# A change to a kernel

A Trainium2 kernel in raw Bass. Each change is traced through the code before it is run; then its result is given, and at the end why.

## The inputs

From the reference program:

~~~python
kernel_name = 'mk_adaln_ffn_d1_seqx_r4_23ee62'
~~~

The reference program's inputs, by name, type and shape:

~~~text
x: float32 [2, 1024, 256]
cond_256: float32 [2, 64]
L0_cond_q_right: float32 [4, 64]
L0_cond_spectral_gate: float32 [1, 1, 1, 64]
L0_ffn_Wr: float32 [8, 256]
L0_ffn_W1: float32 [8, 256, 1024]
L0_ffn_b1: float32 [8, 1024]
L0_ffn_W2: float32 [8, 1024, 256]
L0_ffn_b2: float32 [8, 256]
~~~

## The kernel

This version passes the check below.

~~~python
from contextlib import ExitStack
import numpy as np
import concourse.bass as bass
from concourse import mybir
F32 = mybir.dt.float32
F32R = mybir.dt.float32r
ALU = mybir.AluOpType
ACT = mybir.ActivationFunctionType
AX = mybir.AxisListType
P = 128
EPS = 1e-8
def rotation_terms():
    w, x, y, z = range(4)
    B = [[(w, 1), (x, 1), (y, 1), (z, 1)],
         [(x, -1), (w, 1), (z, -1), (y, 1)],
         [(y, -1), (z, 1), (w, 1), (x, -1)],
         [(z, -1), (y, -1), (x, 1), (w, 1)]]
    J = [[0, -1, -1, -1], [1, 0, -1, 1], [1, 1, 0, -1], [1, -1, 1, 0]]
    component = np.zeros((4, 4, 4), int)
    sign = np.zeros((4, 4, 4), np.float32)
    for o in range(4):
        for c in range(4):
            terms = [B[o][c]] + [(B[k][c][0], J[o][k] * B[k][c][1]) for k in range(4) if k != o]
            for t, (q, s) in enumerate(terms):
                component[o, c, t], sign[o, c, t] = q, s
    return component, sign
def adaln_ffn(nc, x, quat_rows, router_rows, W1, W2, b2, out):
    n_batch, n_seq, C = x.shape
    n_experts, _, F = W1.shape
    E7 = n_experts - 1
    LANES = C // 4
    BLOCK = 512
    N_BLOCKS = n_batch * n_seq // BLOCK
    LAST = N_BLOCKS - 1
    TT = BLOCK // P
    SQ = 32
    QUADS = P // SQ
    KC = C // P
    FT = F // P
    SLOTS = 4
    LAG = 2
    NE = n_experts
    N_QUAT = 4 + 16 + 1
    WARM_UP = 5
    CHUNK = 2 * P
    N_CHUNKS = F // CHUNK
    W2_TILES = 2
    assert C == KC * P == CHUNK and KC == 2 and FT == 2 * N_CHUNKS and N_CHUNKS == 4
    x_blocks = x.rearrange("a (b p j) c -> (a b) p j c", p=P, j=TT)
    x_squares = x.rearrange("a (b t n) (q c) -> (a b) q t n c", t=SQ, n=QUADS * TT, q=QUADS)
    out_blocks = out.rearrange("a (b p j) c -> (a b) p j c", p=P, j=TT)
    with ExitStack() as ctx:
        def sb(name, shape, dt=F32):
            return ctx.enter_context(nc.sbuf_tensor(name, shape, dt))
        def sem(name):
            return ctx.enter_context(nc.semaphore(name))
        ident = sb("ident", [P, P])
        lane_eye = sb("lane_eye", [P, SQ])
        quats = sb("quats", [P, KC * N_QUAT + 16])
        lane_quats = quats[:, 0:KC * N_QUAT].rearrange("p (k n) -> p k n", k=KC)
        left_terms = lane_quats[:, :, 0:4]
        right_terms = lane_quats[:, :, 4:20]
        gate = lane_quats[:, :, 20:21]
        signs = quats[:, KC * N_QUAT:]
        squares = sb("squares", [P, KC, 2 + 1 + 4 + 1])
        norms = sb("norms", [P, 2, KC])
        inv_norms = sb("inv_norms", [P, 2, KC])
        minus_half = sb("minus_half", [P, 2, KC])
        signed = sb("signed", [P, KC, 16])
        terms = sb("terms", [P, KC * 4, 4])
        M = sb("M", [P, KC, 4])
        gated = sb("gated", [P, KC, 4])
        inv_both = sb("inv_both", [P, KC])
        scaled = sb("scaled", [P, KC * 4])
        R = sb("R", [P, KC * 4, SQ])
        small_rows = sb("small_rows", [FT, C + P])
        wr_cols = sb("wr_cols", [P, KC, NE])
        b1_cols = sb("b1_cols", [P, FT])
        w1_raw = sb("w1_raw", [P, KC, F])
        b2_all = sb("b2_all", [P, C])
        w2 = sb("w2", [P, FT, C])
        w1_hi = sb("w1_hi", [P, KC, F], F32R)
        w1_lo = sb("w1_lo", [P, KC, F], F32R)
        wr_hi_lo = sb("wr_hi_lo", [P, KC, QUADS, SQ], F32R)
        w2_parts = sb("w2_parts", [P, FT, 2, C], F32R)
        x_in = sb("x_in", [P, TT, C])
        x_sq = sb("x_sq", [P, QUADS * TT, LANES])
        xT = sb("xT", [P, KC, BLOCK])
        xT_hi = [sb(f"xT_hi{i}", [P, KC, BLOCK], F32R) for i in range(2)]
        xT_lo = [sb(f"xT_lo{i}", [P, KC, BLOCK], F32R) for i in range(2)]
        h_all = sb("h_all", [P, SLOTS, BLOCK])
        h_hi = sb("h_hi", [P, SLOTS, BLOCK], F32R)
        h_lo = sb("h_lo", [P, SLOTS, BLOCK], F32R)
        logits_hi_lo = sb("logits_hi_lo", [P, TT, SQ])
        logits = sb("logits", [P, TT, NE])
        logit_max = sb("logit_max", [P, TT])
        shifted = sb("shifted", [P, TT, NE])
        e_const = sb("e_const", [P, 1])
        exps = sb("exps", [P, TT, NE])
        exp_sum = sb("exp_sum", [P, TT])
        inv_sum = sb("inv_sum", [P, TT])
        prob = sb("prob", [P, TT])
        rest = sb("rest", [P, TT, C])
        part = sb("part", [P, TT, C])
        y = sb("y", [P, TT, C])
        warm = sb("warm", [P, 1])
        acc = [ctx.enter_context(nc.psum_tensor(f"acc{j}", [P, 512], F32)) for j in range(TT)]
        acc_high = [bank[:, 0:C] for bank in acc]
        acc_low = [bank[:, C:2 * C] for bank in acc]
        pre = [ctx.enter_context(nc.psum_tensor(f"pre{i}", [P, 512], F32)) for i in range(2)]
        lT_bank = ctx.enter_context(nc.psum_tensor("lT_bank", [P, 512], F32))
        extra = ctx.enter_context(nc.psum_tensor("extra", [P, 512], F32))
        logitsT = lT_bank[:, :].rearrange("p (j s t) -> p j s t", j=TT, s=QUADS)
        xT_ps = acc[2:]
        wrT_ps = pre[1][:, 0:KC * NE].rearrange("p (k e) -> p k e", k=KC)
        b1_ps = pre[1][:, 32:32 + FT]
        wr_ps = pre[1][:, 64:64 + KC * NE].rearrange("p (k e) -> p k e", k=KC)
        fold_banks = [bank[:, :].rearrange("p (k f) -> p k f", k=KC) for bank in (acc[0], acc[1], lT_bank, extra)]
        q_loaded = sem("q_loaded")
        small_loaded = sem("small_loaded")
        first_x_loaded = [sem(f"first_x_loaded{i}") for i in range(2)]
        w1_loaded = [sem(f"w1_loaded{i}") for i in range(N_CHUNKS)]
        w2_loaded = [sem(f"w2_loaded{i}") for i in range(FT // W2_TILES)]
        b2_loaded = sem("b2_loaded")
        x_loaded = sem("x_loaded")
        x_sq_loaded = sem("x_sq_loaded")
        stored = sem("stored")
        warm_zeroed = sem("warm_zeroed")
        zeroed = sem("zeroed")
        ident_ready = sem("ident_ready")
        consts_ready = sem("consts_ready")
        wr_padded = sem("wr_padded")
        step = sem("step")
        norms_ready = sem("norms_ready")
        inv_norms_ready = sem("inv_norms_ready")
        R_ready = sem("R_ready")
        small_transposed = sem("small_transposed")
        small_copied = sem("small_copied")
        folded = sem("folded")
        wr_folded = sem("wr_folded")
        wr_hi_ready = sem("wr_hi_ready")
        wr_lo_ready = sem("wr_lo_ready")
        w1_hi_ready = sem("w1_hi_ready")
        w1_lo_ready = sem("w1_lo_ready")
        w2_hi_ready = sem("w2_hi_ready")
        w2_lo_ready = sem("w2_lo_ready")
        first_x_turned = sem("first_x_turned")
        x_turned = sem("x_turned")
        xT_hi_ready = sem("xT_hi_ready")
        xT_lo_ready = sem("xT_lo_ready")
        logitsT_done = sem("logitsT_done")
        logits_turned = sem("logits_turned")
        logits_summed = sem("logits_summed")
        max_ready = sem("max_ready")
        shifted_ready = sem("shifted_ready")
        exps_ready = sem("exps_ready")
        sum_ready = sem("sum_ready")
        inv_sum_ready = sem("inv_sum_ready")
        prob_ready = sem("prob_ready")
        rest_ready = sem("rest_ready")
        pre_done = sem("pre_done")
        h_hi_ready = sem("h_hi_ready")
        h_ready = sem("h_ready")
        h_lo_ready = sem("h_lo_ready")
        acc_done = sem("acc_done")
        tile_done = sem("tile_done")
        part_ready = sem("part_ready")
        y_ready = sem("y_ready")
        block = ctx.enter_context(nc.Block())
        def chunk(i):
            return slice(i * CHUNK, (i + 1) * CHUNK)
        def store(engine, j):
            engine.wait_ge(y_ready, TT * LAST + j + 1)
            engine.dma_start(out_blocks[LAST, :, j, :], y[:, j, :]).then_inc(stored, 16)
        @block.sync
        def _(sp):
            sp.dma_start(quats[:, :], quat_rows).then_inc(q_loaded, 16)
            for i in range(2):
                tiles = slice(i * TT // 2, (i + 1) * TT // 2)
                sp.dma_start(x_in[:, tiles, :], x_blocks[0, :, tiles, :]).then_inc(first_x_loaded[i], 16)
            w1_rows = W1[E7].rearrange("(p k) f -> p k f", p=P)
            for i in range(N_CHUNKS):
                sp.dma_start(w1_raw[:, :, chunk(i)], w1_rows[:, :, chunk(i)]).then_inc(w1_loaded[i], 16)
            w2_tiles = W2[E7].rearrange("(t p) c -> p t c", p=P)
            for i in range(FT // W2_TILES):
                tiles = slice(i * W2_TILES, (i + 1) * W2_TILES)
                sp.dma_start(w2[:, tiles, :], w2_tiles[:, tiles, :]).then_inc(w2_loaded[i], 16)
            def load_squares(b):
                for q in range(QUADS):
                    sp.dma_start(x_sq[q * SQ:(q + 1) * SQ, :, :], x_squares[b, q]).then_inc(x_sq_loaded, 16)
            load_squares(1)
            sp.dma_start(b2_all[:, :], b2[E7:E7 + 1, :].to_broadcast([P, C])).then_inc(b2_loaded, 16)
            for b in range(N_BLOCKS):
                if b > 0:
                    sp.wait_ge(y_ready, TT * b)
                    sp.dma_start(out_blocks[b - 1], y[:, :, :]).then_inc(stored, 16)
                if b + 2 < N_BLOCKS:
                    sp.wait_ge(x_turned, KC * (b + 1))
                    load_squares(b + 2)
                if b < LAST:
                    sp.wait_ge(rest_ready, TT * (b + 1))
                    sp.dma_start(x_in[:, :, :], x_blocks[b + 1]).then_inc(x_loaded, 16)
            for j in range(0, TT, 2):
                store(sp, j)
            sp.wait_ge(stored, 16 * (LAST + TT))
        @block.gpsimd
        def _(pool):
            nc.gpsimd.memset(ident[:, :], 0.0).then_inc(zeroed, 1)
            pool.wait_ge(zeroed, 1)
            nc.gpsimd.affine_select(out=ident[:, :], in_=ident[:, :], compare_op=ALU.not_equal, fill=1.0,
                                    base=0, pattern=[[-1, P]], channel_multiplier=1).then_inc(ident_ready, 1)
            nc.gpsimd.memset(minus_half[:, :, :], -0.5).then_inc(consts_ready, 1)
            nc.gpsimd.memset(e_const[:, :], float(np.e)).then_inc(consts_ready, 1)
            nc.gpsimd.memset(wr_hi_lo[:, :, :, :].bitcast(F32), 0.0).then_inc(wr_padded, 1)
            pool.wait_ge(consts_ready, 2)
            pool.wait_ge(norms_ready, 2)
            nc.gpsimd.tensor_tensor(inv_norms[:, :, :], norms[:, :, :], minus_half[:, :, :],
                                    ALU.pow).then_inc(inv_norms_ready, 1)
            for b in range(N_BLOCKS):
                pool.wait_ge(max_ready, b + 1)
                nc.gpsimd.tensor_tensor(shifted[:, :, :], logits[:, :, :],
                                        logit_max[:, :].unsqueeze(2).to_broadcast([P, TT, NE]),
                                        ALU.subtract).then_inc(shifted_ready, 1)
                pool.wait_ge(shifted_ready, b + 1)
                nc.gpsimd.tensor_tensor(exps[:, :, :], e_const[:, :].unsqueeze(2).to_broadcast([P, TT, NE]),
                                        shifted[:, :, :], ALU.pow).then_inc(exps_ready, 1)
        @block.scalar
        def _(act):
            act.dma_start(small_rows[:, :], router_rows).then_inc(small_loaded, 16)
            act.wait_ge(warm_zeroed, 1)
            nc.scalar.activation(warm[:, :], warm[:, :], ACT.Gelu)
            def split_x(b, k):
                if b == 0:
                    act.wait_ge(first_x_turned, k + 1)
                else:
                    act.wait_ge(x_turned, KC * (b - 1) + k + 1)
                nc.scalar.activation(xT_hi[b % 2][:, k, :], xT_ps[k][:, :] if b == 0 else xT[:, k, :],
                                     ACT.Copy).then_inc(xT_hi_ready, 1)
            def split_w1(i):
                act.wait_ge(folded, i + 1)
                nc.scalar.activation(w1_hi[:, :, chunk(i)], fold_banks[i], ACT.Copy).then_inc(w1_hi_ready, 1)
            def split_router():
                act.wait_ge(wr_folded, 1)
                act.wait_ge(wr_padded, 1)
                nc.scalar.activation(wr_hi_lo[:, :, :, 0:NE],
                                     wr_ps.unsqueeze(2).to_broadcast([P, KC, QUADS, NE]),
                                     ACT.Copy).then_inc(wr_hi_ready, 1)
            def gelu(b, f):
                act.wait_ge(pre_done, FT * b + f + 1)
                if f >= SLOTS:
                    act.wait_ge(acc_done, (FT - 1) * b + f + 1 - SLOTS)
                elif b > 0 and f == SLOTS - 1:
                    act.wait_ge(tile_done, TT * b)
                elif b > 0:
                    act.wait_ge(acc_done, (FT - 1) * (b - 1) + FT + f + 1 - SLOTS)
                s = f % SLOTS
                nc.scalar.activation(h_hi[:, s, :], pre[f % 2][:, :], ACT.Gelu,
                                     bias=b1_cols[:, f:f + 1]).then_inc(h_hi_ready, 1)
                nc.scalar.activation(h_all[:, s, :], pre[f % 2][:, :], ACT.Gelu,
                                     bias=b1_cols[:, f:f + 1]).then_inc(h_ready, 1)
            for k in range(KC):
                split_x(0, k)
            split_w1(0)
            split_w1(1)
            split_router()
            act.wait_ge(small_copied, 2)
            for b in range(N_BLOCKS):
                for f in range(FT):
                    gelu(b, f)
                    if b == 0 and f < 2:
                        split_w1(2 + f)
                    if f == 4 and b < LAST:
                        for k in range(KC):
                            split_x(b + 1, k)
            for j in range(1, TT, 2):
                store(act, j)
        @block.vector
        def _(dve):
            nc.vector.memset(warm[:, :], 0.0).then_inc(warm_zeroed, 1)
            nc.vector.memset(squares[:, :, :], EPS).then_inc(step, 1)
            dve.wait_ge(ident_ready, 1)
            nc.vector.tensor_reduce(lane_eye[:, :], ident[:, :].rearrange("p (o l) -> p l o", l=SQ),
                                    AX.X, ALU.add).then_inc(step, 1)
            dve.wait_ge(q_loaded, 16)
            dve.wait_ge(step, 2)
            nc.vector.tensor_tensor(squares[:, :, 0:2], left_terms[:, :, 0:2], left_terms[:, :, 0:2],
                                    ALU.mult).then_inc(step, 1)
            nc.vector.tensor_tensor(squares[:, :, 3:7], right_terms[:, :, ::4], right_terms[:, :, ::4],
                                    ALU.mult).then_inc(step, 1)
            nc.vector.tensor_tensor(signed[:, :, :], right_terms, signs.unsqueeze(1).to_broadcast([P, KC, 16]),
                                    ALU.mult).then_inc(step, 1)
            dve.wait_ge(step, 4)
            nc.vector.tensor_reduce(norms[:, 0, :], squares[:, :, 0:3], AX.X, ALU.add).then_inc(norms_ready, 1)
            nc.vector.tensor_reduce(norms[:, 1, :], squares[:, :, 3:8], AX.X, ALU.add).then_inc(norms_ready, 1)
            dve.wait_ge(step, 5)
            for k in range(KC):
                nc.vector.tensor_tensor(terms[:, 4 * k:4 * k + 4, :],
                                        signed[:, k, :].rearrange("p (c t) -> p c t", t=4),
                                        left_terms[:, k, :].unsqueeze(1).to_broadcast([P, 4, 4]),
                                        ALU.mult).then_inc(step, 1)
            dve.wait_ge(step, 7)
            nc.vector.tensor_reduce(M[:, :, :].rearrange("p k c -> p (k c)"), terms[:, :, :],
                                    AX.X, ALU.add).then_inc(step, 1)
            dve.wait_ge(step, 8)
            nc.vector.tensor_tensor(gated[:, :, :], M[:, :, :], gate.to_broadcast([P, KC, 4]),
                                    ALU.mult).then_inc(step, 1)
            dve.wait_ge(inv_norms_ready, 1)
            nc.vector.tensor_tensor(inv_both[:, :], inv_norms[:, 0, :], inv_norms[:, 1, :],
                                    ALU.mult).then_inc(step, 1)
            dve.wait_ge(step, 10)
            nc.vector.tensor_tensor(scaled[:, :].rearrange("p (k c) -> p k c", k=KC), gated[:, :, :],
                                    inv_both[:, :].unsqueeze(2).to_broadcast([P, KC, 4]),
                                    ALU.mult).then_inc(step, 1)
            dve.wait_ge(step, 11)
            nc.vector.tensor_tensor(R[:, :, :], lane_eye[:, :].unsqueeze(1).to_broadcast([P, KC * 4, SQ]),
                                    scaled[:, :].unsqueeze(2).to_broadcast([P, KC * 4, SQ]),
                                    ALU.mult).then_inc(R_ready, 1)
            dve.wait_ge(small_transposed, 1)
            nc.vector.tensor_copy(wr_cols[:, :, :], wrT_ps).then_inc(small_copied, 1)
            nc.vector.tensor_copy(b1_cols[:, :], b1_ps).then_inc(small_copied, 1)
            def split_x(b, k):
                dve.wait_ge(xT_hi_ready, KC * b + k + 1)
                nc.vector.tensor_tensor(xT_lo[b % 2][:, k, :], xT_ps[k][:, :] if b == 0 else xT[:, k, :],
                                        xT_hi[b % 2][:, k, :].bitcast(F32), ALU.subtract).then_inc(xT_lo_ready, 1)
            def split_w1(i):
                dve.wait_ge(w1_hi_ready, i + 1)
                nc.vector.tensor_tensor(w1_lo[:, :, chunk(i)], fold_banks[i], w1_hi[:, :, chunk(i)].bitcast(F32),
                                        ALU.subtract).then_inc(w1_lo_ready, 1)
            def split_router():
                dve.wait_ge(wr_hi_ready, 1)
                nc.vector.tensor_tensor(wr_hi_lo[:, :, :, NE:2 * NE],
                                        wr_ps.unsqueeze(2).to_broadcast([P, KC, QUADS, NE]),
                                        wr_hi_lo[:, :, :, 0:NE].bitcast(F32), ALU.subtract).then_inc(wr_lo_ready, 1)
            def split_w2(i):
                tiles = slice(i * W2_TILES, (i + 1) * W2_TILES)
                dve.wait_ge(w2_loaded[i], 16)
                nc.vector.tensor_copy(w2_parts[:, tiles, 0, :], w2[:, tiles, :]).then_inc(w2_hi_ready, 1)
                dve.wait_ge(w2_hi_ready, i + 1)
                nc.vector.tensor_tensor(w2_parts[:, tiles, 1, :], w2[:, tiles, :],
                                        w2_parts[:, tiles, 0, :].bitcast(F32), ALU.subtract).then_inc(w2_lo_ready, 1)
            def turn_x(b):
                dve.wait_ge(x_sq_loaded, 16 * QUADS * b)
                for k in range(KC):
                    nc.vector.transpose(xT[:, k, :].rearrange("p (j t s) -> p j s t", j=TT, s=QUADS),
                                        x_sq[:, :, k::KC].rearrange("p (s j) c -> p j s c", j=TT)
                                        ).then_inc(x_turned, 1)
            def low_hidden(b, f):
                s = f % SLOTS
                dve.wait_ge(h_ready, FT * b + f + 1)
                nc.vector.tensor_tensor(h_lo[:, s, :], h_all[:, s, :], h_hi[:, s, :].bitcast(F32),
                                        ALU.subtract).then_inc(h_lo_ready, 1)
            def logits_of(b):
                dve.wait_ge(logitsT_done, b + 1)
                for s in range(QUADS):
                    rows = slice(s * SQ, (s + 1) * SQ)
                    nc.vector.transpose(logits_hi_lo[rows, :, :], logitsT[rows, :, s, :]).then_inc(logits_turned, 1)
                dve.wait_ge(logits_turned, QUADS * (b + 1))
                nc.vector.tensor_reduce(logits[:, :, :],
                                        logits_hi_lo[:, :, 0:2 * NE].rearrange("p j (h e) -> p j e h", h=2),
                                        AX.X, ALU.add).then_inc(logits_summed, 1)
                dve.wait_ge(logits_summed, b + 1)
                nc.vector.tensor_reduce(logit_max[:, :], logits[:, :, :], AX.X, ALU.max).then_inc(max_ready, 1)
            def probability(b):
                dve.wait_ge(exps_ready, b + 1)
                nc.vector.tensor_reduce(exp_sum[:, :], exps[:, :, :], AX.X, ALU.add).then_inc(sum_ready, 1)
                dve.wait_ge(sum_ready, b + 1)
                nc.vector.reciprocal(inv_sum[:, :], exp_sum[:, :]).then_inc(inv_sum_ready, 1)
                dve.wait_ge(inv_sum_ready, b + 1)
                nc.vector.tensor_tensor(prob[:, :], exps[:, :, E7], inv_sum[:, :], ALU.mult).then_inc(prob_ready, 1)
                dve.wait_ge(prob_ready, b + 1)
            def bias_and_x(b, j):
                if b == 0:
                    dve.wait_ge(b2_loaded, 16)
                    dve.wait_ge(first_x_loaded[j * 2 // TT], 16)
                else:
                    dve.wait_ge(x_loaded, 16 * b)
                nc.vector.scalar_tensor_tensor(
                    out=rest[:, j, :], in0=b2_all[:, :], scalar=prob[:, j:j + 1], in1=x_in[:, j, :],
                    op0=ALU.mult, op1=ALU.add).then_inc(rest_ready, 1)
            def finish(b):
                if b > 0:
                    dve.wait_ge(stored, 16 * b)
                dve.wait_ge(rest_ready, TT * (b + 1))
                for j in range(TT):
                    dve.wait_ge(tile_done, TT * b + j + 1)
                    more = rest
                    if b < LAST:
                        nc.vector.scalar_tensor_tensor(
                            out=part[:, j, :], in0=acc_low[j], scalar=prob[:, j:j + 1], in1=rest[:, j, :],
                            op0=ALU.mult, op1=ALU.add).then_inc(part_ready, 1)
                        dve.wait_ge(part_ready, TT * b + j + 1)
                        more = part
                    nc.vector.scalar_tensor_tensor(
                        out=y[:, j, :], in0=acc_high[j], scalar=prob[:, j:j + 1], in1=more[:, j, :],
                        op0=ALU.mult, op1=ALU.add).then_inc(y_ready, 1)
            for k in range(KC):
                split_x(0, k)
            split_w1(0)
            split_w1(1)
            split_router()
            split_w2(0)
            for b in range(N_BLOCKS):
                if b > 0:
                    finish(b - 1)
                low_hidden(b, 0)
                if b == 0:
                    split_w1(2)
                    split_w2(1)
                    low_hidden(b, 1)
                    split_w1(3)
                    logits_of(b)
                else:
                    logits_of(b)
                    low_hidden(b, 1)
                low_hidden(b, 2)
                if b == 0:
                    split_w2(2)
                    low_hidden(b, 3)
                if b < LAST:
                    turn_x(b + 1)
                if b == 0:
                    split_w2(3)
                else:
                    low_hidden(b, 3)
                low_hidden(b, 4)
                if b < LAST:
                    for k in range(KC):
                        split_x(b + 1, k)
                probability(b)
                bias_and_x(b, 0)
                bias_and_x(b, 1)
                low_hidden(b, 5)
                bias_and_x(b, 2)
                bias_and_x(b, 3)
                low_hidden(b, 6)
                low_hidden(b, 7)
            finish(LAST)
        @block.tensor
        def _(pe):
            pe.wait_ge(ident_ready, 1)
            for _ in range(WARM_UP):
                nc.tensor.matmul(lT_bank[:, 0:P], ident[:, :], ident[:, :], start=True, stop=True)
            pe.wait_ge(small_loaded, 16)
            for k in range(KC):
                nc.tensor.transpose(wrT_ps[:, k, :], small_rows[:, k:C:KC], ident[0:NE, 0:NE])
            nc.tensor.transpose(b1_ps, small_rows[:, C:C + P], ident[0:FT, 0:FT]).then_inc(small_transposed, 1)
            channels = x_in[:, :, :].rearrange("p j (m k) -> p j k m", k=KC)
            for i in range(2):
                pe.wait_ge(first_x_loaded[i], 16)
                for k in range(KC):
                    for j in range(i * TT // 2, (i + 1) * TT // 2):
                        last = nc.tensor.transpose(xT_ps[k][:, j * P:(j + 1) * P], channels[:, j, k], ident[:, :])
                    if i == 1:
                        last.then_inc(first_x_turned, 1)
            def fold(i):
                pe.wait_ge(w1_loaded[i], 16)
                for k in range(KC):
                    last = nc.tensor.matmul(fold_banks[i][:, k, :], R[:, 4 * k:4 * k + 4, :], w1_raw[:, k, chunk(i)],
                                            start=True, stop=True)
                last.then_inc(folded, 1)
            def fold_router():
                pe.wait_ge(small_copied, 2)
                for k in range(KC):
                    last = nc.tensor.matmul(wr_ps[:, k, :], R[:, 4 * k:4 * k + 4, :], wr_cols[:, k, :],
                                            start=True, stop=True)
                last.then_inc(wr_folded, 1)
            def router(b):
                if b == 0:
                    pe.wait_ge(wr_lo_ready, 1)
                    pe.wait_ge(w1_lo_ready, 3)
                else:
                    pe.wait_ge(logits_turned, QUADS * b)
                pe.wait_ge(xT_lo_ready, KC * (b + 1))
                for k in range(KC):
                    for part_of_x in (xT_hi, xT_lo):
                        last = nc.tensor.matmul(lT_bank[:, :], wr_hi_lo[:, k, :, :], part_of_x[b % 2][:, k, :],
                                                start=(k == 0 and part_of_x is xT_hi),
                                                stop=(k == KC - 1 and part_of_x is xT_lo))
                last.then_inc(logitsT_done, 1)
            def very_first_product():
                cols = slice(0, P)
                hi, lo = xT_hi[0], xT_lo[0]
                pe.wait_ge(w1_hi_ready, 1)
                for k in range(KC):
                    pe.wait_ge(xT_hi_ready, k + 1)
                    nc.tensor.matmul(pre[0][:, :], w1_hi[:, k, cols], hi[:, k, :], start=(k == 0), stop=False)
                for k in range(KC):
                    pe.wait_ge(xT_lo_ready, k + 1)
                    nc.tensor.matmul(pre[0][:, :], w1_hi[:, k, cols], lo[:, k, :], start=False, stop=False)
                pe.wait_ge(w1_lo_ready, 1)
                for k in range(KC):
                    last = nc.tensor.matmul(pre[0][:, :], w1_lo[:, k, cols], hi[:, k, :],
                                            start=False, stop=(k == KC - 1))
                last.then_inc(pre_done, 1)
            def first_product(b, f):
                if b == 0 and f == 1:
                    pe.wait_ge(wr_lo_ready, 1)
                elif b == 0 and f % 2 == 0:
                    pe.wait_ge(w1_lo_ready, f // 2 + 1)
                if not (b == 0 and f < 2):
                    pe.wait_ge(h_ready, FT * b + f - 1)
                bank = pre[f % 2]
                cols = slice(f * P, (f + 1) * P)
                hi, lo = xT_hi[b % 2], xT_lo[b % 2]
                steps = [(w1_hi, hi, 0), (w1_hi, lo, 0), (w1_hi, hi, 1), (w1_hi, lo, 1), (w1_lo, hi, 0), (w1_lo, hi, 1)]
                for n, (w, part_of_x, k) in enumerate(steps):
                    last = nc.tensor.matmul(bank[:, :], w[:, k, cols], part_of_x[:, k, :],
                                            start=(n == 0), stop=(n == len(steps) - 1))
                last.then_inc(pre_done, 1)
            def high(b, f, j):
                rows = h_hi[:, f % SLOTS, j * P:(j + 1) * P]
                if b < LAST:
                    nc.tensor.matmul(acc[j][:, :], rows, w2_parts[:, f, :, :], start=(f == 0), stop=False)
                else:
                    nc.tensor.matmul(acc_high[j], rows, w2_parts[:, f, 0, :], start=(f == 0), stop=False)
                    nc.tensor.matmul(acc_high[j], rows, w2_parts[:, f, 1, :], start=False, stop=False)
            def low(b, f, j):
                return nc.tensor.matmul(acc_high[j], h_lo[:, f % SLOTS, j * P:(j + 1) * P], w2_parts[:, f, 0, :],
                                        start=False, stop=(f == FT - 1))
            def second_product(b, f):
                if b == 0 and f % W2_TILES == 0:
                    pe.wait_ge(w2_lo_ready, f // W2_TILES + 1)
                pe.wait_ge(h_hi_ready, FT * b + f + 1)
                if f == FT - 1:
                    pe.wait_ge(h_lo_ready, FT * b + f + 1)
                    for j in range(TT):
                        high(b, f, j)
                        low(b, f, j).then_inc(tile_done, 1)
                    return
                for j in range(TT):
                    if f == 0 and b > 0:
                        pe.wait_ge(y_ready, TT * (b - 1) + j + 1)
                    high(b, f, j)
                pe.wait_ge(h_lo_ready, FT * b + f + 1)
                for j in range(TT):
                    last = low(b, f, j)
                last.then_inc(acc_done, 1)
            pe.wait_ge(R_ready, 1)
            fold(0)
            fold_router()
            fold(1)
            for b in range(N_BLOCKS):
                for f in range(FT):
                    if b == 0 and f == 0:
                        very_first_product()
                    else:
                        first_product(b, f)
                    if b == 0 and f < 2:
                        fold(2 + f)
                    if b == 0 and f == LAG:
                        router(0)
                    if b > 0 and f == 0:
                        second_product(b - 1, FT - 1)
                    if f >= LAG:
                        second_product(b, f - LAG)
                second_product(b, FT - 2)
                if b < LAST:
                    router(b + 1)
            second_product(LAST, FT - 1)
def kernel(**inputs):
    import concourse.bacc as _bacc
    from concourse.bass_utils import run_bass_kernel_spmd as _run
    q_right = np.asarray(inputs["L0_cond_q_right"])
    n_quat, lanes = q_right.shape
    n_experts, hidden = inputs["L0_ffn_b1"].shape
    component, sign = rotation_terms()
    by_lane = [np.reshape(a, (-1, lanes // 2, 2)) for a in
               (inputs["cond_256"], q_right, inputs["L0_cond_spectral_gate"])]
    left, right, gate = [a.transpose(1, 2, 0) for a in by_lane]
    quat_rows = np.concatenate([np.concatenate(
        [left[:, :, [0, 1, 1, 1]], right[:, :, component[o].reshape(16)], gate], axis=2) for o in range(n_quat)])
    sign_rows = np.repeat(sign.reshape(n_quat, 16), lanes // 2, axis=0)
    arrays = {
        "x": inputs["x"],
        "quat_rows": np.concatenate([quat_rows.reshape(P, -1), sign_rows], axis=1),
        "router_rows": np.concatenate([inputs["L0_ffn_Wr"],
                                       np.reshape(inputs["L0_ffn_b1"][n_experts - 1], (hidden // P, P))], axis=1),
        "W1": inputs["L0_ffn_W1"],
        "W2": inputs["L0_ffn_W2"],
        "b2": inputs["L0_ffn_b2"],
    }
    arrays = {name: np.ascontiguousarray(a) for name, a in arrays.items()}
    nc = _bacc.Bacc("TRN2", target_bir_lowering=False, num_devices=1)
    args = [nc.dram_tensor(f"in_{name}", a.shape, mybir.dt.from_np(a.dtype), kind="ExternalInput").ap()
            for name, a in arrays.items()]
    out = nc.dram_tensor("out", arrays["x"].shape, F32, kind="ExternalOutput").ap()
    adaln_ffn(nc, *args, out)
    r = _run(nc, [{f"in_{name}": a for name, a in arrays.items()}], core_ids=[0])
    return r.results[0]["out"]
~~~

## The check

Each version is built for the chip and then run in the instruction-level simulator with its race detector on. The run must end, and the outputs must be finite and agree with the reference within bounds. A version can fail by a data race, a semaphore race, a deadlock, NaN or inf, wrong values, a read of memory that it has not written, or a refusal by the build. The simulator fills memory that was never written with NaN and refuses most reads of bytes that still belong to an earlier tile.

## Change 1, to the kernel above

~~~diff
--- before.py
+++ after.py
@@ -41,7 +41,7 @@
     LAG = 2
     NE = n_experts
     N_QUAT = 4 + 16 + 1
-    WARM_UP = 5
+    WARM_UP = 6
     CHUNK = 2 * P
     N_CHUNKS = F // CHUNK
     W2_TILES = 2
@@ -70,8 +70,7 @@
         terms = sb("terms", [P, KC * 4, 4])
         M = sb("M", [P, KC, 4])
         gated = sb("gated", [P, KC, 4])
-        inv_both = sb("inv_both", [P, KC])
-        scaled = sb("scaled", [P, KC * 4])
+        R_raw = sb("R_raw", [P, KC * 4, SQ])
         R = sb("R", [P, KC * 4, SQ])
         small_rows = sb("small_rows", [FT, C + P])
         wr_cols = sb("wr_cols", [P, KC, NE])
@@ -103,7 +102,8 @@
         rest = sb("rest", [P, TT, C])
         part = sb("part", [P, TT, C])
         y = sb("y", [P, TT, C])
-        warm = sb("warm", [P, 1])
+        warm = sb("warm", [P, P])
+        gelu_scratch = sb("gelu_scratch", [P, 1])
         acc = [ctx.enter_context(nc.psum_tensor(f"acc{j}", [P, 512], F32)) for j in range(TT)]
         acc_high = [bank[:, 0:C] for bank in acc]
         acc_low = [bank[:, C:2 * C] for bank in acc]
@@ -112,10 +112,11 @@
         extra = ctx.enter_context(nc.psum_tensor("extra", [P, 512], F32))
         logitsT = lT_bank[:, :].rearrange("p (j s t) -> p j s t", j=TT, s=QUADS)
         xT_ps = acc[2:]
-        wrT_ps = pre[1][:, 0:KC * NE].rearrange("p (k e) -> p k e", k=KC)
-        b1_ps = pre[1][:, 32:32 + FT]
-        wr_ps = pre[1][:, 64:64 + KC * NE].rearrange("p (k e) -> p k e", k=KC)
-        fold_banks = [bank[:, :].rearrange("p (k f) -> p k f", k=KC) for bank in (acc[0], acc[1], lT_bank, extra)]
+        wrT_ps = extra[:, 0:KC * NE].rearrange("p (k e) -> p k e", k=KC)
+        b1_ps = extra[:, 32:32 + FT]
+        wr_ps = extra[:, 64:64 + KC * NE].rearrange("p (k e) -> p k e", k=KC)
+        first_fold_banks = [bank[:, 0:CHUNK] for bank in acc[:KC]]
+        fold_banks = [None] + [bank[:, :].rearrange("p (k f) -> p k f", k=KC) for bank in (lT_bank, extra, acc[3])]
         q_loaded = sem("q_loaded")
         small_loaded = sem("small_loaded")
         first_x_loaded = [sem(f"first_x_loaded{i}") for i in range(2)]
@@ -140,6 +141,8 @@
         wr_folded = sem("wr_folded")
         wr_hi_ready = sem("wr_hi_ready")
         wr_lo_ready = sem("wr_lo_ready")
+        w1_first_hi_ready = sem("w1_first_hi_ready")
+        w1_first_lo_ready = sem("w1_first_lo_ready")
         w1_hi_ready = sem("w1_hi_ready")
         w1_lo_ready = sem("w1_lo_ready")
         w2_hi_ready = sem("w2_hi_ready")
@@ -174,7 +177,6 @@
             engine.dma_start(out_blocks[LAST, :, j, :], y[:, j, :]).then_inc(stored, 16)
         @block.sync
         def _(sp):
-            sp.dma_start(quats[:, :], quat_rows).then_inc(q_loaded, 16)
             for i in range(2):
                 tiles = slice(i * TT // 2, (i + 1) * TT // 2)
                 sp.dma_start(x_in[:, tiles, :], x_blocks[0, :, tiles, :]).then_inc(first_x_loaded[i], 16)
@@ -226,9 +228,10 @@
                                         shifted[:, :, :], ALU.pow).then_inc(exps_ready, 1)
         @block.scalar
         def _(act):
+            act.dma_start(quats[:, :], quat_rows).then_inc(q_loaded, 16)
             act.dma_start(small_rows[:, :], router_rows).then_inc(small_loaded, 16)
             act.wait_ge(warm_zeroed, 1)
-            nc.scalar.activation(warm[:, :], warm[:, :], ACT.Gelu)
+            nc.scalar.activation(gelu_scratch[:, :], warm[:, 0:1], ACT.Gelu)
             def split_x(b, k):
                 if b == 0:
                     act.wait_ge(first_x_turned, k + 1)
@@ -237,7 +240,7 @@
                 nc.scalar.activation(xT_hi[b % 2][:, k, :], xT_ps[k][:, :] if b == 0 else xT[:, k, :],
                                      ACT.Copy).then_inc(xT_hi_ready, 1)
             def split_w1(i):
-                act.wait_ge(folded, i + 1)
+                act.wait_ge(folded, KC * (i + 1))
                 nc.scalar.activation(w1_hi[:, :, chunk(i)], fold_banks[i], ACT.Copy).then_inc(w1_hi_ready, 1)
             def split_router():
                 act.wait_ge(wr_folded, 1)
@@ -260,15 +263,15 @@
                                      bias=b1_cols[:, f:f + 1]).then_inc(h_ready, 1)
             for k in range(KC):
                 split_x(0, k)
-            split_w1(0)
+            split_router()
             split_w1(1)
-            split_router()
             act.wait_ge(small_copied, 2)
             for b in range(N_BLOCKS):
                 for f in range(FT):
                     gelu(b, f)
-                    if b == 0 and f < 2:
-                        split_w1(2 + f)
+                    if b == 0 and f == 0:
+                        split_w1(2)
+                        split_w1(3)
                     if f == 4 and b < LAST:
                         for k in range(KC):
                             split_x(b + 1, k)
@@ -304,26 +307,33 @@
             dve.wait_ge(step, 8)
             nc.vector.tensor_tensor(gated[:, :, :], M[:, :, :], gate.to_broadcast([P, KC, 4]),
                                     ALU.mult).then_inc(step, 1)
-            dve.wait_ge(inv_norms_ready, 1)
-            nc.vector.tensor_tensor(inv_both[:, :], inv_norms[:, 0, :], inv_norms[:, 1, :],
-                                    ALU.mult).then_inc(step, 1)
-            dve.wait_ge(step, 10)
-            nc.vector.tensor_tensor(scaled[:, :].rearrange("p (k c) -> p k c", k=KC), gated[:, :, :],
-                                    inv_both[:, :].unsqueeze(2).to_broadcast([P, KC, 4]),
-                                    ALU.mult).then_inc(step, 1)
-            dve.wait_ge(step, 11)
-            nc.vector.tensor_tensor(R[:, :, :], lane_eye[:, :].unsqueeze(1).to_broadcast([P, KC * 4, SQ]),
-                                    scaled[:, :].unsqueeze(2).to_broadcast([P, KC * 4, SQ]),
-                                    ALU.mult).then_inc(R_ready, 1)
+            dve.wait_ge(step, 9)
+            nc.vector.tensor_tensor(R_raw[:, :, :], lane_eye[:, :].unsqueeze(1).to_broadcast([P, KC * 4, SQ]),
+                                    gated[:, :, :].rearrange("p k c -> p (k c)").unsqueeze(2)
+                                    .to_broadcast([P, KC * 4, SQ]), ALU.mult).then_inc(step, 1)
             dve.wait_ge(small_transposed, 1)
             nc.vector.tensor_copy(wr_cols[:, :, :], wrT_ps).then_inc(small_copied, 1)
             nc.vector.tensor_copy(b1_cols[:, :], b1_ps).then_inc(small_copied, 1)
+            dve.wait_ge(step, 10)
+            dve.wait_ge(inv_norms_ready, 1)
+            for k in range(KC):
+                mine = slice(4 * k, 4 * k + 4)
+                nc.vector.tensor_scalar(R[:, mine, :], R_raw[:, mine, :], inv_norms[:, 0, k:k + 1],
+                                        inv_norms[:, 1, k:k + 1], ALU.mult, ALU.mult).then_inc(R_ready, 1)
             def split_x(b, k):
                 dve.wait_ge(xT_hi_ready, KC * b + k + 1)
                 nc.vector.tensor_tensor(xT_lo[b % 2][:, k, :], xT_ps[k][:, :] if b == 0 else xT[:, k, :],
                                         xT_hi[b % 2][:, k, :].bitcast(F32), ALU.subtract).then_inc(xT_lo_ready, 1)
+            def first_w1_high(k):
+                dve.wait_ge(folded, k + 1)
+                nc.vector.tensor_copy(w1_hi[:, k, chunk(0)], first_fold_banks[k]).then_inc(w1_first_hi_ready, 1)
+            def first_w1_low(k):
+                dve.wait_ge(w1_first_hi_ready, k + 1)
+                nc.vector.tensor_tensor(w1_lo[:, k, chunk(0)], first_fold_banks[k],
+                                        w1_hi[:, k, chunk(0)].bitcast(F32),
+                                        ALU.subtract).then_inc(w1_first_lo_ready, 1)
             def split_w1(i):
-                dve.wait_ge(w1_hi_ready, i + 1)
+                dve.wait_ge(w1_hi_ready, i)
                 nc.vector.tensor_tensor(w1_lo[:, :, chunk(i)], fold_banks[i], w1_hi[:, :, chunk(i)].bitcast(F32),
                                         ALU.subtract).then_inc(w1_lo_ready, 1)
             def split_router():
@@ -394,10 +404,13 @@
                         out=y[:, j, :], in0=acc_high[j], scalar=prob[:, j:j + 1], in1=more[:, j, :],
                         op0=ALU.mult, op1=ALU.add).then_inc(y_ready, 1)
             for k in range(KC):
+                first_w1_high(k)
+            for k in range(KC):
                 split_x(0, k)
-            split_w1(0)
+            for k in range(KC):
+                first_w1_low(k)
+            split_router()
             split_w1(1)
-            split_router()
             split_w2(0)
             for b in range(N_BLOCKS):
                 if b > 0:
@@ -405,9 +418,9 @@
                 low_hidden(b, 0)
                 if b == 0:
                     split_w1(2)
+                    split_w1(3)
+                    low_hidden(b, 1)
                     split_w2(1)
-                    low_hidden(b, 1)
-                    split_w1(3)
                     logits_of(b)
                 else:
                     logits_of(b)
@@ -437,9 +450,10 @@
             finish(LAST)
         @block.tensor
         def _(pe):
+            pe.wait_ge(warm_zeroed, 1)
+            for _ in range(WARM_UP):
+                nc.tensor.matmul(lT_bank[:, 0:P], warm[:, :], warm[:, :], start=True, stop=True)
             pe.wait_ge(ident_ready, 1)
-            for _ in range(WARM_UP):
-                nc.tensor.matmul(lT_bank[:, 0:P], ident[:, :], ident[:, :], start=True, stop=True)
             pe.wait_ge(small_loaded, 16)
             for k in range(KC):
                 nc.tensor.transpose(wrT_ps[:, k, :], small_rows[:, k:C:KC], ident[0:NE, 0:NE])
@@ -454,10 +468,16 @@
                         last.then_inc(first_x_turned, 1)
             def fold(i):
                 pe.wait_ge(w1_loaded[i], 16)
+                if i == 2:
+                    pe.wait_ge(wr_lo_ready, 1)
+                elif i == 3:
+                    pe.wait_ge(xT_lo_ready, KC)
                 for k in range(KC):
-                    last = nc.tensor.matmul(fold_banks[i][:, k, :], R[:, 4 * k:4 * k + 4, :], w1_raw[:, k, chunk(i)],
-                                            start=True, stop=True)
-                last.then_inc(folded, 1)
+                    if i == 0:
+                        pe.wait_ge(R_ready, k + 1)
+                    nc.tensor.matmul(first_fold_banks[k] if i == 0 else fold_banks[i][:, k, :],
+                                     R[:, 4 * k:4 * k + 4, :], w1_raw[:, k, chunk(i)],
+                                     start=True, stop=True).then_inc(folded, 1)
             def fold_router():
                 pe.wait_ge(small_copied, 2)
                 for k in range(KC):
@@ -467,7 +487,7 @@
             def router(b):
                 if b == 0:
                     pe.wait_ge(wr_lo_ready, 1)
-                    pe.wait_ge(w1_lo_ready, 3)
+                    pe.wait_ge(w1_lo_ready, 1)
                 else:
                     pe.wait_ge(logits_turned, QUADS * b)
                 pe.wait_ge(xT_lo_ready, KC * (b + 1))
@@ -477,28 +497,31 @@
                                                 start=(k == 0 and part_of_x is xT_hi),
                                                 stop=(k == KC - 1 and part_of_x is xT_lo))
                 last.then_inc(logitsT_done, 1)
-            def very_first_product():
-                cols = slice(0, P)
+            def opening():
+                tiles = [slice(f * P, (f + 1) * P) for f in range(2)]
                 hi, lo = xT_hi[0], xT_lo[0]
-                pe.wait_ge(w1_hi_ready, 1)
-                for k in range(KC):
-                    pe.wait_ge(xT_hi_ready, k + 1)
-                    nc.tensor.matmul(pre[0][:, :], w1_hi[:, k, cols], hi[:, k, :], start=(k == 0), stop=False)
-                for k in range(KC):
-                    pe.wait_ge(xT_lo_ready, k + 1)
-                    nc.tensor.matmul(pre[0][:, :], w1_hi[:, k, cols], lo[:, k, :], start=False, stop=False)
-                pe.wait_ge(w1_lo_ready, 1)
-                for k in range(KC):
-                    last = nc.tensor.matmul(pre[0][:, :], w1_lo[:, k, cols], hi[:, k, :],
-                                            start=False, stop=(k == KC - 1))
-                last.then_inc(pre_done, 1)
+                for f in range(2):
+                    for k in range(KC):
+                        if f == 0:
+                            pe.wait_ge(w1_first_hi_ready, k + 1)
+                            pe.wait_ge(xT_hi_ready, k + 1)
+                        nc.tensor.matmul(pre[f][:, :], w1_hi[:, k, tiles[f]], hi[:, k, :], start=(k == 0), stop=False)
+                for f in range(2):
+                    for k in range(KC):
+                        if f == 0:
+                            pe.wait_ge(xT_lo_ready, k + 1)
+                        nc.tensor.matmul(pre[f][:, :], w1_hi[:, k, tiles[f]], lo[:, k, :], start=False, stop=False)
+                for f in range(2):
+                    for k in range(KC):
+                        if f == 0:
+                            pe.wait_ge(w1_first_lo_ready, k + 1)
+                        last = nc.tensor.matmul(pre[f][:, :], w1_lo[:, k, tiles[f]], hi[:, k, :],
+                                                start=False, stop=(k == KC - 1))
+                    last.then_inc(pre_done, 1)
             def first_product(b, f):
-                if b == 0 and f == 1:
-                    pe.wait_ge(wr_lo_ready, 1)
-                elif b == 0 and f % 2 == 0:
-                    pe.wait_ge(w1_lo_ready, f // 2 + 1)
-                if not (b == 0 and f < 2):
-                    pe.wait_ge(h_ready, FT * b + f - 1)
+                if b == 0 and f % 2 == 0:
+                    pe.wait_ge(w1_lo_ready, f // 2)
+                pe.wait_ge(h_ready, FT * b + f - 1)
                 bank = pre[f % 2]
                 cols = slice(f * P, (f + 1) * P)
                 hi, lo = xT_hi[b % 2], xT_lo[b % 2]
@@ -528,6 +551,8 @@
                         low(b, f, j).then_inc(tile_done, 1)
                     return
                 for j in range(TT):
+                    if f == 0 and b == 0 and j == 3:
+                        pe.wait_ge(w1_lo_ready, 3)
                     if f == 0 and b > 0:
                         pe.wait_ge(y_ready, TT * (b - 1) + j + 1)
                     high(b, f, j)
@@ -535,18 +560,16 @@
                 for j in range(TT):
                     last = low(b, f, j)
                 last.then_inc(acc_done, 1)
-            pe.wait_ge(R_ready, 1)
             fold(0)
             fold_router()
             fold(1)
+            opening()
+            fold(2)
+            fold(3)
             for b in range(N_BLOCKS):
                 for f in range(FT):
-                    if b == 0 and f == 0:
-                        very_first_product()
-                    else:
+                    if b > 0 or f > 1:
                         first_product(b, f)
-                    if b == 0 and f < 2:
-                        fold(2 + f)
                     if b == 0 and f == LAG:
                         router(0)
                     if b > 0 and f == 0:
~~~

### Trace

1. The hunks, in order.
- `WARM_UP` 5→6.
- `inv_both` and `scaled` go; `R_raw` [128,8,32] arrives.
- `warm` grows to [P,P]; `gelu_scratch` is new.
- `wrT_ps`, `b1_ps`, `wr_ps` move from `pre[1]` to `extra`. Fold 0 uses `acc[0]`, `acc[1]` columns 0:256; folds 1, 2, 3 use `lT_bank`, `extra`, `acc[3]`.
- Semaphores `w1_first_hi_ready` and `w1_first_lo_ready` are new.
- The `quats` DMA moves to the ACT queue; the warm Gelu writes `gelu_scratch`.
- ACT `split_w1` waits `KC*(i+1)`; ACT order is router, 1, then 2 and 3 after gelu(0,0).
- DVE: R is built from `R_raw` by `tensor_scalar`; `first_w1_high/low` are new; `split_w1` waits `i`; the order changes.
- PE: warm-up uses `warm`; `fold` has new waits and increments; `router(0)` waits `w1_lo_ready` 1; `opening` replaces the first two products; `first_product` waits `f//2`; `high` at j == 3 has a new wait; folds 2 and 3 now stand after `opening`, before the block loop.

2. Warm-up. DVE `memset(warm)` increments `warm_zeroed`; PE and ACT both wait for 1 and only read `warm`. ACT writes `gelu_scratch`, which nobody reads. The whole [P,P] is written before the matmuls. Their output lies in `lT_bank`, next written by fold(1) on the same engine with `start=True`. `pe.wait_ge(ident_ready, 1)` still precedes the transposes that use `ident`. Nothing is exposed.

3. The `step` counts. memset 1, lane_eye 2, squares 3 and 4, signed 5, terms 6 and 7, M 8, gated 9, R_raw 10. The waits run 2, 4, 5, 7, 8, 9, 10. `R_raw` reads `gated` after 9 and `lane_eye` after 2; R reads `R_raw` after 10. Can R read `inv_norms` early? `dve.wait_ge(inv_norms_ready, 1)` stands before the loop, and Pool's one instruction writes both rows. The same-engine read-after-write hazard that the Trainium skill's VectorE page warns of is covered by these waits.

4. Legality and value of the new `tensor_scalar`. Input [P,4,32] in SBUF, two [P,1] fp32 scalars of one dtype, which the Trainium skill's page on DVE scalar operands requires. Result is R_raw·inv0[k]·inv1[k], with row 4k+c matching the flattened `gated` (k c). It equals the old product up to rounding. SBUF grows by about 1.5 KiB; the tensors come to roughly 120 KiB in all, so space is ample.

5. Small transposes now in `extra`. PE writes `wrT_ps` and `b1_ps`, then increments `small_transposed`. DVE copies both, taking `small_copied` to 2. Does PE write `extra` during those reads? Its next writes go to `acc[2]`, `acc[3]` (x), then `acc[0]`, `acc[1]` (fold 0); `fold_router` waits `small_copied` 2 before touching `extra`. No collision. DVE performs these copies before waiting for `inv_norms_ready`, and Pool needs only `norms_ready` 2, issued earlier, so no cycle forms.

6. fold(0). k=0 waits `R_ready` 1, writes `acc[0]`, folded=1; k=1 waits 2, writes `acc[1]`, folded=2. DVE `first_w1_high(0)` reads `acc[0]` after folded 1 while PE writes `acc[1]`: another bank. `first_w1_low(k)` waits `w1_first_hi_ready` k+1. Later folds reach R only after PE passed `R_ready` 2. Output is F32R via `tensor_copy`, and the two 256-column halves cover chunk 0.

7. Counts of `folded`: fold 1 → 4, fold 2 → 6, fold 3 → 8. ACT waits 4, 6, 8. `w1_hi_ready` reaches 1, 2, 3; DVE waits 1, 2, 3; `w1_lo_ready` reaches 1, 2, 3. All agree, and the increments for each semaphore come from one in-order engine.

8. Does fold(2) overwrite router weights in `extra` still being read? ACT reads `wr_ps`, increments `wr_hi_ready`; DVE waits for that, reads, increments `wr_lo_ready`. fold(2) has `pe.wait_ge(wr_lo_ready, 1)`, which covers both readers. fold(3) writes `acc[3]`, which is `xT_ps[1]`; its wait `xT_lo_ready` 2 follows DVE's read, itself behind ACT's `xT_hi_ready` 2. Both closed.

9. ACT against DVE on a bank. While DVE reads `extra` in its router split, ACT may read `lT_bank`. While DVE reads `lT_bank` for split 1, ACT may read `pre[0]`, since fold data is read by DVE only after `w1_hi_ready`. While DVE reads `extra` for split 2, ACT may read `acc[3]` for split 3. In x splitting ACT goes on to `acc[3]` as DVE reads `acc[2]`. At each point the banks differ.

10. `opening`. Hi·hi: f=0 k=0 waits `w1_first_hi_ready` 1 and `xT_hi_ready` 1 with `start`; k=1 waits 2 and 2; f=1 repeats on `pre[1]` with its own `start`. Then hi·lo, then lo·hi, whose f=0 waits reach 2 and cover f=1. `pre_done` becomes 1 after `pre[0]` is complete and 2 after `pre[1]`. Interleaved groups sit in different banks, so neither `start` clears the other's bits. gelu(0,0) reads `pre[0]` while PE writes only `pre[1]`. `pre[1]` no longer has earlier readers.

11. Later products. f=2 waits `w1_lo_ready` 1 and `h_ready` 1, so both Gelu reads of `pre[0]` are over. f=3 waits `h_ready` 2 and shares chunk 1. f=4 waits 2 and 3; f=6 waits 3 and 5; f=7 waits `h_ready` 6. In block 1, f=0 waits 8-1=7, which is gelu(0,6), the last user of `pre[0]`. The indices hold.

12. `router(0)` writes `lT_bank`, last holding fold 1. `w1_lo_ready` 1 follows DVE's read, and ACT's before it. `wr_lo_ready` and `xT_lo_ready` 2 cover the operands.

13. `second_product(0,0)` overwrites the four accumulators. `acc[0]`, `acc[1]`: last read by `first_w1_low`, and `opening` waited `w1_first_lo_ready` 2. `acc[2]`: `xT_lo_ready` 2 was waited. `acc[3]`: last read by `split_w1(3)`; at j == 3 stands `pe.wait_ge(w1_lo_ready, 3)` before `high`. Its start flag at f=0 discards old sums.

14. A cycle? PE runs fold 0, router, fold 1, opening, fold 2, fold 3, product 2, router(0), second_product(0,0). DVE runs first highs, x lows, first lows, router, split 1, w2(0), low_hidden 0, splits 2 and 3, low_hidden 1, w2(1), logits. ACT runs x, router, split 1, gelu 0, splits 2 and 3, gelu 1. fold 2 needs DVE's router split; ACT split 2 needs fold 2, already issued without gelu 0. The j == 3 wait needs DVE split 3, which needs ACT split 3, fold 3 and low_hidden 0, all earlier. `logits_of(0)` needs router(0), which needs split 1. No wait points forward in a loop.

15. DMA. `quats` and `small_rows` are issued from ACT with separate semaphores at 16 each, so sharing a queue implies no order that is relied on. Each has its consumer's wait.

16. Weighing. No fault was found in order, count, bank, value or space. The riskiest new access is fold 3 in `acc[3]`, beside transposed x and then the accumulator; `pe.wait_ge(xT_lo_ready, KC)` and the `w1_lo_ready` 3 wait at j == 3 close it on both sides. The forecast is a pass, with slight doubt over builder details of `tensor_scalar`.

Verdict before the run: it passes the check (chance of passing: 93 in 100).

### Result

The version passed the check. It also gave the right result on a Trainium2 chip.

## Why change 1 passed

A near version failed with a data race:

~~~text
PsumBankConflict: PSUM bank conflict (core 0): DVE READ(acc0) and the earlier PE WRITE(acc0) both use PSUM bank 0, partitions 0-31, and nothing orders them: the earlier instruction is PE instruction #19 and engine DVE is only synchronized with PE instructions through #18.
Prior Instruction I-623 :  PE Matmult wait:S[R_ready]>=2 out=[dt.float32@acc0_set+256:[[512, 128], [1, 256]]] in=[dt.float32@w1_raw_set+1024:[[2048, 128], [1, 256]], dt.float32@R_set+128:[[256, 128], [1, 128]]] start_tensor_calc=True stop_tensor_calc=True tile_size=(128, 128) tile_position=(0, 0)  update:S[folded]++1
[cut]
~~~

From that version to this one (the hunks that bear on the fault; 8 others are left out):

~~~diff
--- before.py
+++ after.py
@@ -116,5 +116,6 @@
         b1_ps = extra[:, 32:32 + FT]
         wr_ps = extra[:, 64:64 + KC * NE].rearrange("p (k e) -> p k e", k=KC)
-        fold_banks = [bank[:, :].rearrange("p (k f) -> p k f", k=KC) for bank in (acc[0], acc[1], lT_bank, extra)]
+        first_fold_banks = [bank[:, 0:CHUNK] for bank in acc[:KC]]
+        fold_banks = [None] + [bank[:, :].rearrange("p (k f) -> p k f", k=KC) for bank in (lT_bank, extra, acc[3])]
         q_loaded = sem("q_loaded")
         small_loaded = sem("small_loaded")
@@ -324,10 +327,12 @@
             def first_w1_high(k):
                 dve.wait_ge(folded, k + 1)
-                nc.vector.tensor_copy(w1_hi[:, k, chunk(0)], fold_banks[0][:, k, :]).then_inc(w1_first_hi_ready, 1)
+                nc.vector.tensor_copy(w1_hi[:, k, chunk(0)], first_fold_banks[k]).then_inc(w1_first_hi_ready, 1)
+            def first_w1_low(k):
+                dve.wait_ge(w1_first_hi_ready, k + 1)
+                nc.vector.tensor_tensor(w1_lo[:, k, chunk(0)], first_fold_banks[k],
+                                        w1_hi[:, k, chunk(0)].bitcast(F32),
+                                        ALU.subtract).then_inc(w1_first_lo_ready, 1)
             def split_w1(i):
-                if i == 0:
-                    dve.wait_ge(w1_first_hi_ready, KC)
-                else:
-                    dve.wait_ge(w1_hi_ready, i)
+                dve.wait_ge(w1_hi_ready, i)
                 nc.vector.tensor_tensor(w1_lo[:, :, chunk(i)], fold_banks[i], w1_hi[:, :, chunk(i)].bitcast(F32),
                                         ALU.subtract).then_inc(w1_lo_ready, 1)
@@ -463,10 +469,13 @@
             def fold(i):
                 pe.wait_ge(w1_loaded[i], 16)
-                if i == N_CHUNKS - 1:
+                if i == 2:
                     pe.wait_ge(wr_lo_ready, 1)
+                elif i == 3:
+                    pe.wait_ge(xT_lo_ready, KC)
                 for k in range(KC):
                     if i == 0:
                         pe.wait_ge(R_ready, k + 1)
-                    nc.tensor.matmul(fold_banks[i][:, k, :], R[:, 4 * k:4 * k + 4, :], w1_raw[:, k, chunk(i)],
+                    nc.tensor.matmul(first_fold_banks[k] if i == 0 else fold_banks[i][:, k, :],
+                                     R[:, 4 * k:4 * k + 4, :], w1_raw[:, k, chunk(i)],
                                      start=True, stop=True).then_inc(folded, 1)
             def fold_router():
~~~

The riskiest point is chunk 0. `first_w1_high(0)` starts reading after `folded` reaches only 1, while PE may still be running the other fold matmul. `first_fold_banks = [bank[:, 0:CHUNK] for bank in acc[:KC]]` keeps this right: k=0 lies in `acc[0]` and k=1 in `acc[1]`.

The near version put both halves in `acc[0]` through `fold_banks[0][:, k, :]`. Its message names PE #19, which waits `R_ready` >= 2 and writes `acc0_set+256`: the k=1 half. DVE was synchronized only through #18, the k=0 matmul (6 warm-ups, 3 small transposes and 8 x transposes come before it). The printed part of the message does not name the DVE instruction, but `first_w1_high(0)` is the read of `acc[0]` that waits only for `folded` 1, which the k=0 matmul gives. The columns were disjoint, but the rule in the Trainium skill's PSUM page, and in the message, goes by bank and 32-partition quadrant.

Fold 3 moved to `acc[3]`. `pe.wait_ge(xT_lo_ready, KC)` guards it before the write, and `pe.wait_ge(w1_lo_ready, 3)` at j == 3 guards it before reuse. What happens without these waits is not run.

The trace in hindsight. The forecast was right. Step 6 decided it: "another bank" is exactly what separates this version from the near one, though step 16 ranked fold 3 as riskier.

Two steps contain false words. Step 9 says "fold data is read by DVE only after `w1_hi_ready`"; chunk 0 is read after `folded` 1 and 2, and its low parts after `w1_first_hi_ready`. Step 10 says gelu(0,0) reads `pre[0]` "while PE writes only `pre[1]`"; `fold(2)` and `fold(3)` may also write `extra` and `acc[3]` then. Neither touches `pre[0]`, so the conclusions stand.

The build and run settle step 16's doubt over `tensor_scalar`, on the chip as well.

To carry over. When a consumer on another engine is released after each matmul instead of after the group, check that the matmuls still in flight write a different PSUM bank or quadrant from the one being read; disjoint columns do not help.
